# A change to a kernel

A Trainium2 kernel in raw Bass. Each change is traced through the code before it is run; then its result is given, and at the end why.

## The inputs

From the reference program:

~~~python
kernel_name = 'mk_vit_tower_d4_tok_img768_r4_b3973d'
~~~

The reference program's inputs, by name, type and shape:

~~~text
x: float32 [16, 3, 96, 96]
L0_tok_W: float32 [192, 768]
L0_tok_b: float32 [192]
L0_tok_pos: float32 [1, 36, 192]
L0_attn_W_attn: float32 [192, 576]
L0_attn_b_attn: float32 [576]
L0_attn_W_proj: float32 [192, 192]
L0_attn_b_proj: float32 [192]
L0_ffn_router_w: float32 [192, 8]
L0_ffn_router_b: float32 [8]
L0_ffn_w1: float32 [8, 192, 512]
L0_ffn_w2: float32 [8, 192, 512]
L0_ffn_w3: float32 [8, 512, 192]
L1_attn_qkv_w: float32 [576, 192]
L1_attn_proj_w: float32 [192, 192]
L1_attn_proj_b: float32 [192]
L1_ffn_qkv_w: float32 [192, 2304]
L1_ffn_qkv_b: float32 [2304]
L1_ffn_q_norm_w: float32 [64]
L1_ffn_q_norm_b: float32 [64]
L1_ffn_k_norm_w: float32 [64]
L1_ffn_k_norm_b: float32 [64]
L1_ffn_wg_w: float32 [192, 10]
L1_ffn_wg0_w: float32 [192, 2]
L1_ffn_wg1_w: float32 [192, 2]
L1_ffn_proj_w: float32 [768, 192]
L1_ffn_proj_b: float32 [192]
L2_attn_gamma: float32 [192]
L2_attn_beta: float32 [192]
L2_attn_w_qkv: float32 [192, 2304]
L2_attn_w_out: float32 [768, 192]
L2_attn_b_out: float32 [192]
L2_ffn_w_router: float32 [8, 192]
L2_ffn_expert_bias: float32 [8]
L2_ffn_Wg: float32 [8, 384, 192]
L2_ffn_Wu: float32 [8, 384, 192]
L2_ffn_Wd: float32 [8, 192, 384]
L2_ffn_sg: float32 [384, 192]
L2_ffn_su: float32 [384, 192]
L2_ffn_sd: float32 [192, 384]
L3_attn_Wq: float32 [192, 192]
L3_attn_bq: float32 [192]
L3_attn_Wk: float32 [192, 192]
L3_attn_bk: float32 [192]
L3_attn_Wv: float32 [192, 192]
L3_attn_bv: float32 [192]
L3_attn_Wo: float32 [192, 192]
L3_attn_bo: float32 [192]
L3_ffn_router_w: float32 [16, 192]
L3_ffn_w1: float32 [192, 3072]
L3_ffn_w2: float32 [3072, 192]
~~~

## The kernel

This version passes the check below. Parts that the changes do not touch are left out, as marked.

~~~python
from contextlib import ExitStack
import numpy as np
import concourse.bass as bass
from concourse import mybir
ALU = mybir.AluOpType
ACT = mybir.ActivationFunctionType
F32 = mybir.dt.float32
F32R = mybir.dt.float32r
BF16 = mybir.dt.bfloat16
X = mybir.AxisListType.X
B, N, C = 16, 36, 192
NC_ = 2
CR = (128, C - 128)
CB = (CR[0], CR[1] + 1)
TP = 96
NG = B * N // TP
TAU = 3
HB = 8
HN = HB * N
NB = N // TAU
TOKF = 768 // 128
VW = 64
# ... lines 23 to 27 left out
        self.name, self.hg, self.dim, self.slot, self.stride = name, heads_of_group, dim, slot, stride
        self.ng = 12 // heads_of_group
        self.fq = heads_of_group * dim
        self.fv = heads_of_group * slot
        self.rows = heads_of_group * stride
        self.tm, self.rope, self.qk_norm = token_major, rope, qk_norm
        self.mask, self.gated, self.double_ln = mask, gated, double_ln
        self.v0 = self.ng * 2 * self.fq
        self.width = self.v0 + self.ng * self.fv
        self.vparts = self.ng * self.fv // 384
        self.vpieces = 4 * self.vparts
        self.units = 2 * self.ng
        self.paired = dim == 16
        self.lag = 2 if qk_norm else 1 if token_major else 0
        self.txs = 3 if qk_norm else 2
        self.first_out = max(self.ng + self.lag + 4, self.units + 1 if token_major else 0)
    def unit(self, u):
        return u % self.ng, u // self.ng
class Moe:
    def __init__(self, name, slots, chunks, up, act, experts, topk, owner, lag):
        self.name, self.slots, self.chunks, self.up, self.act = name, slots, chunks, up, act
        self.experts, self.topk, self.owner, self.lag = experts, topk, owner, lag
        self.gated = {"l0f": 7, "l2f": 11, "l3f": 17}[name]
        self.rings = 1 if name == "l0f" else 2
        self.bank = 0 if up else 2
        self.per = chunks * 2
        self.units = slots * self.per
        self.width = chunks * 128 * (2 if up else 1)
# ... lines 56 to 62 left out
    def at(self, i):
# ... lines 64 to 66 left out
        half, slot, ch = n // (2 * self.chunks), n // self.chunks % 2, n % self.chunks
# ... lines 68 to 75 left out
        u, before = self.at(i), self.at(i - 1) if i else 0
        return i == 0 or (self.expert(u), self.unit(u)[1]) != (self.expert(before), self.unit(before)[1])
A0 = Attn("l0a", 3, 16, 32, N, True, rope=True, mask="causal")
A1 = Attn("l1f", 2, 64, 64, N, True, qk_norm=True, gated=True)
A2 = Attn("l2a", 2, 64, 64, N, False, double_ln=True)
A3 = Attn("l3a", 3, 16, 32, N, False, mask="band")
ATTNS = [A0, A1, A2, A3]
# ... lines 83 to 86 left out
MOES = [M0, M2, M3]
A0.then, A1.then, A2.then, A3.then = M0, None, M2, M3
UNIT0 = {a.name: sum(x.units for x in ATTNS[:i]) for i, a in enumerate(ATTNS)}
TM0 = {A0.name: 0, A1.name: A0.units}
V0 = {a.name: sum(2 * x.vpieces for x in ATTNS[:i]) for i, a in enumerate(ATTNS)}
# ... lines 92 to 96 left out
RING = 2
PARTS = 9
WG_ = 1024
GRP = 14
STAGES = [("attn", A0), ("moe", M0), ("grid", None), ("attn", A1), ("attn", A2), ("moe", M2), ("attn", A3), ("moe", M3)]
XT1_N = [2 * sum(1 for k, a in STAGES[:i] if a is not A2) for i in range(len(STAGES))]
XT0_N = [2 * sum(1 for k, a in STAGES[:i] if k != "attn" or a.tm) for i in range(len(STAGES))]
PADDED = [A0, A1, A3]
ROUTER = {"l0f": (0, 8), "l2f": (2, 8), "l3f": (3, 16)}
LN0 = [2 * i + 2 * sum(1 for k, a in STAGES[:i] if k == "attn" and a.double_ln) for i in range(len(STAGES))]
TAKEN = [2 * sum(1 for k, _ in STAGES[:i] if k == "attn") for i in range(len(STAGES) + 1)]
YN = [sum(1 for k, _ in STAGES[:i] if k != "moe") for i in range(len(STAGES) + 1)]
XV_N = {"l0a": 0, "l1f": 1, "l2a": 2, "l3a": 3}
# ... lines 110 to 121 stand in the diff
    n = slot_index(m, s)
    return max((i for i in range(n) if SLOTS[i][1] % RING == s % RING), default=None)
def slot_uses(m, s):
    return sum(SLOTS[i][1] % RING == s % RING for i in range(slot_index(m, s) + 1))
# ... lines 126 to 132 left out
def bass_vit_tower(nc, t, out):
    with ExitStack() as ctx:
# ... lines 135 to 139 left out
        def sem(name):
            return ctx.enter_context(nc.semaphore(name))
        PS = ctx.enter_context(nc.psum_tensor("PS", [128, 8, 512], F32))
# ... lines 143 to 157 left out
        MIX = sb("MIX", [128, NC_ * B * VW])
        XV = MIX[:, :].rearrange("k (c n) -> k c n", c=NC_)
# ... lines 160 to 164 left out
        mh = sb("mh", [128, 6])
# ... lines 166 to 177 left out
        wqkv = {"l0a": sb("wqkv_l0a", [128, NC_, A0.width])}
        W2L = over("W2L", [128, NC_, A2.width])
        wqkv["l1f"] = sb("wqkv_l1f", [128, NC_, A1.width])
# ... lines 181 to 204 left out
        DW = [sb("DW0", [128, 4, 2 * C], F32R)]
# ... lines 206 to 209 left out
        with ExitStack() as place:
            def sb1(name, shape, dt=F32):
                return place.enter_context(nc.sbuf_tensor(name, shape, dt))
            QB = [sb1(f"QB{r}", [128, HB, 128]) for r in range(2)]
            KS = [sb1(f"KS{r}", [128, HN]) for r in range(2)]
            VS = sb1("VS", [128, HB, 768])
# ... lines 216 to 256 left out
        AH = [sb(f"AH{r}", [128, HN], F32R) for r in range(PARTS)]
        AL = [sb(f"AL{r}", [128, HN], F32R) for r in range(PARTS)]
        S = {n: sem(n) for n in (
# ... lines 260 to 263 left out
            "tm_ready", "tm_square", "tm_taken", "tm_sum", "tm_rstd", "tm_done", "qk_ready", "q_sb", "k_sb", "v_ready", "v_sb",
            "s_ready", "s_taken", "e_ready", "p_sb", "pt_ready", "pt_sb", "o_ready", "o_sb", "y_ready",
            "bias_added", "y_taken", "qk_pads",
            "w2_hi", "w2_lo", "x2_made", "x2_hi",
            "logits", "gates_made", "gates_in", "r_shift", "r_tanh", "r_half", "r_square", "r_exp",
            "g_ready", "sg_ready", "a_ready", "am_ready", "ah_hi", "ah_lo", "w3_done",
            "gu_hi", "gu_lo", "dn_hi", "dn_lo",
            "comb_made", "ct_ready", "ct_sb", "cb_ready", "cb_sb0", "cb_sb1", "f_sb", "ysum_ready",
            "grid_ready", "grid_sb", "grid_s", "grid_e", "grid_o", "grid_turned", "grid_osb",
# ... lines 273 to 278 stand in the diff
        GQ = BIG[0:TP, :]
        GO = XN[:, :, :].rearrange("p g f -> p (g f)")
        GT = OT[0:64, 9 * C:18 * C]
        FIRST = CONSTS.index("bias0") + 1
        consts = [(dst[tuple(slice(None) for _ in dst.shape)], t[n]) for dst, n in zip(
            [cst, posb, bias[:, 0, :], mh, rope, masks, bias[:, 1:, :], gb, qn, ebias, *wr, sel], CONSTS)]
# ... lines 285 to 299 left out
        def grid_product(j):
            qkv = GQ.rearrange("p (j k f) -> p j k f", j=2, k=3)
# ... lines 302 to 304 left out
        def q_views(a, u, h):
            q = QB[u % 2][0:a.fq, :, h * a.stride:h * a.stride + N]
            if a.tm:
                return (q.rearrange("f b (n t) -> f b n t", t=TAU),
                        PS[0:a.fq, 0, 0:HN].rearrange("f (t b n) -> f b n t", t=TAU, b=HB))
            return q, PS[0:a.fq, 0, 0:HN].rearrange("f (b n) -> f b n", b=HB)
        block = ctx.enter_context(nc.Block())
        def tile(ap2, j, tau, width=TP):
            return ap2[:, HN * j + tau:HN * (j + 1):TAU]
        @block.sync
        def _(sp):
            for k in range(TOKF):
# ... lines 317 to 329 stand in the diff
                w, r, before = m.width, s % RING, slot_before(m, s)
                if before is not None:
                    sp.wait_ge(S["gu_hi"], 2 * (before + 1))
                    sp.wait_ge(S["gu_lo"], 2 * (before + 1))
                sp.dma_start(RG[r][:, 0, 0:w], t["gu_" + m.name][s, 0:128]).then_inc(gu_in[r], 16)
                for half in (0, 64):
                    sp.dma_start(RG[r][half:half + 64, 1, 0:w], t["gu_" + m.name][s, 128:C]).then_inc(gu_in[r], 16)
            def down_weights(m, s):
                r, before = s % RING, slot_before(m, s)
                if before is not None:
                    sp.wait_ge(S["dn_hi"], before + 1)
                    sp.wait_ge(S["dn_lo"], before + 1)
                sp.dma_start(RD[r][:, 0:m.chunks * C], t["wd_" + m.name][s]).then_inc(dn_in[r], 16)
# ... lines 343 to 349 left out
            for c in range(NC_):
                sp.dma_start(wg[0:CB[c], c, :], t[f"wg_{c}"]).then_inc(in_att["grid"], 16)
            sp.dma_start(wgp[:, :, :], t["wgp"]).then_inc(in_att["grid"], 16)
            qkv(A1)
            proj(A1)
            proj(A2)
            slots(M0, RING, M0.slots)
            slots(M2, 0, RING)
            sp.wait_ge(S["y_ready"], 2)
            qkv(A3)
            proj(A3)
            sp.wait_ge(S["gates_made"], 1)
            for hh in range(2):
# ... lines 363 to 370 stand in the diff
                    up_weights(M2, s + 1)
                down_weights(M2, s)
            up_weights(M3, 0)
# ... lines 374 to 377 left out
            for j in range(2):
                sp.wait_ge(S["h_out"], j + 1)
                sp.dma_start(out.rearrange("b n f -> (b n) f").rearrange("(j p t) f -> j p (t f)", j=2, t=TAU)[j],
                             H[:, TAU * j:TAU * (j + 1), :].rearrange("p t f -> p (t f)")).then_inc(S["out_written"], 16)
            sp.wait_ge(S["out_written"], 32)
        @block.tensor
        def _(pe):
            mm, tr = nc.tensor.matmul, nc.tensor.transpose
            def turn(k, j):
                moe = STAGES[k][0] == "moe" or STAGES[k][1] is A2
                for tau in range(TAU):
                    if tau == 0:
                        pe.wait_ge(S["ln_normed"], 2 * k + j + 1)
                    for c in range(NC_):
                        x = XN[:, TAU * j + tau, c * 128:c * 128 + CR[c]]
                        last = tr(PS[0:CR[c], 4 + 2 * j + c, tau * TP:(tau + 1) * TP], x, cst[0:TP, 0:TP])
                        if moe and c:
                            last = mm(PS[64:128, 5 + 2 * j, tau * TP:(tau + 1) * TP], x, cst[0:TP, 0:TP],
                                      start=True, stop=True)
                last.then_inc(S["ln_turned"], 1)
# ... lines 398 to 400 left out
            def wait_xv(a, j):
                pe.wait_ge(S["xv0_ready"], 2 * XV_N[a.name] + j + 1)
                pe.wait_ge(S["xv1_ready"], 2 * XV_N[a.name] + j + 1)
            def router(i, e, stage, j):
                wait_xt(stage, j)
                if j == 0:
                    pe.wait_ge(S["x_split"], 2 * MOES.index(STAGES[stage][1]) + 1)
# ... lines 408 to 411 left out
                if j == 1:
                    last.then_inc(S["logits"], 1)
# ... lines 414 to 416 left out
            def moe(m, stage):
                u0, mi = MU0[m.name], MOES.index(m)
                def hidden(u):
# ... lines 420 to 428 left out
                    for k in ((1, 0) if m.up else (0,)):
                        if m.up and u == 0 and k == 0:
                            pe.wait_ge(S["y_taken"], TAKEN[stage])
# ... lines 432 to 463 left out
                def down(i):
                    u = m.at(i)
                    s, j, ch = m.unit(u)
                    I = u0 + i
# ... lines 468 to 473 left out
                    W, hi, lo = DW[s % RING][:, ch], AH[I % PARTS][:, :], AL[I % PARTS][:, :]
# ... lines 475 to 480 left out
                    mm(FB(j, 1), both, lo, start=False, stop=final).then_inc(S["w3_done"], 1)
# ... lines 482 to 511 left out
                if stage + 1 < len(STAGES):
                    keep_clock(14, 0)
                    turn(stage + 1, 0)
                by_tokens(1)
# ... lines 516 to 528 stand in the diff
                        if a.qk_norm:
                            pe.wait_ge(S["tm_taken"], u)
                        else:
                            pe.wait_ge(S["tm_done"], TM0[a.name] + u)
                    if g == 0:
                        wait_xt(stage, j)
# ... lines 535 to 540 left out
                    last.then_inc(S["tm_ready"], 1)
                def split_products(o, pairs):
                    for n, (w, x) in enumerate(pairs):
                        last = mm(o, w, x, start=(n == 0), stop=(n == len(pairs) - 1))
                    return last
                def qk(u):
                    g, j = a.unit(u)
                    U = u0 + u
                    if a.tm:
                        pe.wait_ge(S["tm_done"], TM0[a.name] + u + 1)
# ... lines 551 to 555 left out
                    for k in range(2):
# ... lines 557 to 564 left out
                        elif a.paired:
                            wide = VW if k == 0 else a.fq
                            for r in range(2):
                                for c in range(NC_):
                                    off = (2 * g + k) * a.fq
                                    last = mm(PS[VW * r:VW * r + wide, k, 0:HN // 2].rearrange("f (b n) -> f b n", n=N),
                                              W[0:CB[c], c, off:off + wide], xv_half(c, j, CB[c])[:, r:HB:2, :],
                                              start=(c == 0), stop=(c == NC_ - 1))
                        elif a is A2:
                            o = (2 * g + k) * a.fq
                            pe.wait_ge(S["w2_lo"], w2_needed(o))
                            last = split_products(PS[:, k, 0:HN].rearrange("f (b n) -> f b n", b=HB), [
                                (w2_high(0, o, o + a.fq), x2(0, j)), (w2_high(0, o, o + a.fq), x2(1, j)),
                                (w2_low(0, o, o + a.fq), x2(0, j)), (w2_high(1, o, o + a.fq), x2(2, j)),
                                (w2_low(1, o, o + a.fq), x2(2, j))])
                        elif a.tm:
                            for tau in range(TAU):
                                last = tr(PS[0:a.fq, k, tau * TP:(tau + 1) * TP],
                                          TX[u % a.txs][:, (2 * tau + k) * a.fq:(2 * tau + k + 1) * a.fq],
                                          cst[0:TP, 0:TP])
                        else:
                            for c in range(NC_):
                                off = (2 * g + k) * a.fq
                                last = mm(PS[0:a.fq, k, 0:HN].rearrange("f (b n) -> f b n", b=HB), W[0:CB[c], c, off:off + a.fq],
                                          xv_half(c, j, CB[c]), start=(c == 0), stop=(c == NC_ - 1))
                    last.then_inc(S["qk_ready"], 1)
                def values(j, p):
                    pair, part = 4 * j + p // a.vparts, p % a.vparts
                    wait_xv(a, j)
                    if p >= 2:
                        pe.wait_ge(S["v_sb"], V0[a.name] + j * a.vpieces + p - 1)
                    if a is A2:
# ... lines 597 to 608 stand in the diff
                def scores(u):
                    U = u0 + u
                    pe.wait_ge(S["q_sb"], U + 1)
                    pe.wait_ge(S["k_sb"], U + 1)
                    if u == 0:
                        pe.wait_ge(S["v_sb"], V0[a.name] + a.vpieces)
# ... lines 615 to 627 left out
                def turn_probs(u):
                    U = u0 + u
# ... lines 630 to 632 left out
                    for i in range(HB // 2):
                        last = tr(PS[:, 4, i * 128:i * 128 + a.rows], PN[u % 2][0:a.rows, 2 * i:2 * i + 2, :],
                                  cst[0:a.rows, 0:a.rows])
                    last.then_inc(S["pt_ready"], 1)
# ... lines 637 to 644 stand in the diff
                    for b in range(HB):
                        i, r = b // 2, VW * (b % 2)
                        for h in range(a.hg):
                            last = mm(OB[a.slot * h:a.slot * (h + 1), b % 2, i * N:(i + 1) * N],
                                      VS[r:r + N, 4 * j + i, g * a.fv + h * a.slot:g * a.fv + (h + 1) * a.slot],
                                      PT[u % 2][r:r + N, i * 128 + h * a.stride:i * 128 + h * a.stride + N],
                                      start=True, stop=True)
                    last.then_inc(S["o_ready"], 1)
                def output(tiles, groups):
                    for t6 in tiles:
                        for g in groups:
# ... lines 656 to 663 stand in the diff
                for i in range(a.units + lag + 4):
                    if a.tm and i < a.units:
                        token_major(i)
                    if i == 0:
# ... lines 668 to 682 stand in the diff
                        output(range(TAU, NG - 1), range(a.ng - 2))
                    if late == 3:
                        output(range(NG - 1, NG), range(a.ng - 2))
                    if 0 <= i - lag - 3 < a.units:
# ... lines 687 to 701 stand in the diff
                output(range(TAU, NG), range(a.ng - 2, a.ng)).then_inc(S["y_ready"], 1)
            def grid_attention(stage):
                pe.wait_ge(in_att["grid"], 48)
                for i in range(NG):
                    j, ks = i // TAU, i % TAU
                    if i == 3:
                        turn(stage, 1)
                    if ks == 0:
                        wait_xt(stage, j)
# ... lines 711 to 718 left out
                for j in range(2):
# ... lines 720 to 733 left out
                    last.then_inc(S["y_ready"], 1)
# ... lines 735 to 757 left out
        def _(act):
            activation = nc.scalar.activation
            def x2_high(k, j):
                for c in range(NC_):
                    act.wait_ge(S["x2_made"], 2 * j + c + 1)
# ... lines 763 to 770 stand in the diff
                def copy(o, i):
                    return activation(o, i, ACT.Copy)
                act.wait_ge(S["ln_turned"], 2 * k + j + 1)
                if kind != "attn" or a.tm:
                    xt_copy(copy, 0, j, kind == "grid").then_inc(S["xt0_ready"], 1)
                if kind == "attn":
                    copy(xv_half(0, j, 128).rearrange("k b (m t) -> k t b m", t=TAU),
                         PS[:, 4 + 2 * j, 0:HN].rearrange("k (t b m) -> k t b m", t=TAU, b=HB)).then_inc(S["xv0_ready"], 1)
# ... lines 779 to 790 left out
            def up_high(m, s, part):
# ... lines 792 to 796 left out
                activation(WH[r][:, part, 0:m.width], RG[r][:, part, 0:m.width], ACT.Copy).then_inc(S["gu_hi"], 1)
            def down_high(m, s):
# ... lines 799 to 802 left out
                activation(DW[r][:, 0:m.chunks, 0:C], RD[r][:, 0:m.chunks * C].rearrange("p (k f) -> p k f", f=C),
                           ACT.Copy).then_inc(S["dn_hi"], 1)
            def moe(m, k):
                u0, mi = MU0[m.name], MOES.index(m)
                def gate(u):
# ... lines 808 to 813 left out
                    else:
                        if u >= 12 * m.rings:
                            act.wait_ge(S["ah_lo"], u0 + m.place(u - 12 * m.rings) + 1)
                        activation(af(m, u), PS[:, m.bank + u % 2, 0:HN], m.act).then_inc(S["a_ready"], 1)
                def high(i):
# ... lines 819 to 821 left out
                    else:
                        act.wait_ge(S["a_ready"], u0 + u + 1)
                    if I >= PARTS:
                        act.wait_ge(S["w3_done"], I - PARTS + 1)
                    activation(AH[I % PARTS][:, :], af(m, u), ACT.Copy).then_inc(S["ah_hi"], 1)
                def weights_turned():
                    act.wait_ge(S["ct_ready"], mi + 1)
                    e2 = 2 * m.experts
                    activation(CT[0:e2, :].rearrange("p (j n) -> p j n", j=2), PS[0:e2, 4:7:2, 0:HN],
                               ACT.Copy).then_inc(S["ct_sb"], 1)
                def spread(e):
                    act.wait_ge(S["cb_ready"], 16 * mi + 2 * e + 1)
                    activation(weight(m, e, 0), PS[:, 6, 0:HN], ACT.Copy).then_inc(cb_sb[0], 1)
# ... lines 835 to 858 left out
                for j in range(2):
                    act.wait_ge(S["w3_done"], u0 + m.half_end(j))
                    for part in range(2):
                        activation(summed(m, j, part), FB(j, part), ACT.Copy).then_inc(S["f_sb"], 1)
            def router_tanh(i, w):
                act.wait_ge(S["r_shift"], i + 1)
                activation(rl[0:TP, 1, 0:w], rl[0:TP, 0, 0:w], ACT.Tanh, scale=1.0 / 16).then_inc(S["r_tanh"], 1)
            def router_squares(i, w):
# ... lines 867 to 871 left out
                activation(x, x, ACT.Square, scale=4.0).then_inc(S["r_square"], 1)
                act.wait_ge(S["r_square"], n + 2)
                activation(x, x, ACT.Square).then_inc(S["r_exp"], 1)
            def router_exp(i, w, rows):
                act.wait_ge(S["r_shift"], i + 1)
                activation(rl[0:rows, 1, 0:w], rl[0:rows, 0, 0:w], ACT.Exp).then_inc(S["r_exp"], 1)
            def attention(a, stage):
                u0 = UNIT0[a.name]
                def keys(u):
# ... lines 881 to 889 left out
                    if a.paired:
                        if u == 0:
                            act.wait_ge(S["qk_pads"], PADDED.index(a) // 2 + 1)
# ... lines 893 to 901 left out
                    elif a.qk_norm:
                        activation(o, i, ACT.Identity, bias=qn[:, 3:4], scale=qn[:, 2:3]).then_inc(S["k_sb"], 1)
                    else:
                        activation(o, i, ACT.Copy).then_inc(S["k_sb"], 1)
                def queries(u):
                    U = u0 + u
                    if u == 0:
                        act.wait_ge(S["pads"], PADDED.index(a) + 1)
                    if U >= 2:
                        act.wait_ge(S["s_ready"], U - 1)
                    for h in range(a.hg):
                        if a.qk_norm:
                            o, i = q_views(a, u, h)
# ... lines 915 to 928 stand in the diff
                    act.wait_ge(S["s_taken"], U + 1)
                    e = ES[u % 2][0:a.rows, :]
                    activation(e, e, ACT.Exp).then_inc(S["e_ready"], 1)
                def probs_turned(u):
                    U = u0 + u
# ... lines 934 to 937 left out
                    activation(view(PT[u % 2][:, :]), view(PS[:, 4, :]), ACT.Copy).then_inc(S["pt_sb"], 1)
                def outs(u):
# ... lines 940 to 943 left out
                    activation(OT[0:a.fv, o:o + HN].rearrange("f (i r n) -> f r i n", i=4, r=2),
                               OB[0:a.fv, :, :].rearrange("f r (i n) -> f r i n", i=4), ACT.Copy).then_inc(S["o_sb"], 1)
                def square(u):
                    n = u + 1
                    act.wait_ge(S["tm_ready"], TM0[a.name] + n)
                    act.wait_ge(S["qk_ready"], u0 + u - 2)
                    activation(TX[u % a.txs][:, :], PSF[0:TP, 1024:1024 + TAU * 256], ACT.Copy).then_inc(S["tm_taken"], 1)
                    act.wait_ge(S["tm_taken"], n)
# ... lines 952 to 955 left out
                for i in range(a.units + lag + 4):
                    if a.qk_norm and i < a.units:
                        square(i)
# ... lines 959 to 976 stand in the diff
                    if 0 <= i - lag - 3 < a.units:
                        probs_turned(i - lag - 3)
                    if 0 <= i - lag - 4 < a.units:
                        outs(i - lag - 4)
# ... lines 981 to 989 stand in the diff
                        down_high(a.then, 0)
                    if a is A0 and i == 7:
                        activation(selr[:, :], sel[:, 0:24], ACT.Copy)
            def clear_pairs():
                zero = nhalf[:, 0:1].to_broadcast([128, HN])
                for r in range(2):
                    last = activation(KS[r][:, :], zero, ACT.Copy, scale=0.0)
                last.then_inc(S["qk_pads"], 1)
            def exponential(j):
                act.wait_ge(S["grid_s"], j + 1)
                e = sg1[:, 1, 0:108]
                activation(e, e, ACT.Exp, scale=0.25).then_inc(S["grid_e"], 1)
            def grid_attention(stage):
                for i in range(0, NG):
# ... lines 1004 to 1006 left out
                    activation(GQ[:, i * 576:(i + 1) * 576].rearrange("p (n w) -> p n w", n=2),
                               PS[0:TP, 2 * (i % 2):2 * (i % 2) + 2, 0:288], ACT.Copy).then_inc(S["grid_sb"], 1)
                    if i == NG - 2:
                        exponential(0)
                for j in range(2):
                    for g in range(TAU * j, TAU * (j + 1)):
                        act.wait_ge(S["grid_turned"], g + 1)
                        activation(GT[:, 3 * g * TP:3 * (g + 1) * TP], PS[0:64, 4 + g % 2, 0:3 * TP],
                                   ACT.Copy).then_inc(S["grid_osb"], 1)
# ... lines 1016 to 1037 left out
        def _(dve):
# ... lines 1039 to 1060 left out
            def evac_xt(k, kind, a, j):
                def copy(o, i):
                    return V.tensor_copy(o, i)
                if a is A2:
                    dve.wait_ge(S["ln_turned"], 2 * k + j + 1)
                    for c in range(NC_):
                        V.tensor_scalar(by_time(x2_full(c, j)), turned_by_time(j, c, 0, 128), gb[:, c:c + 1],
                                        gb[:, 2 + c:3 + c], ALU.mult, ALU.add).then_inc(S["x2_made"], 1)
                    for c in range(NC_):
                        dve.wait_ge(S["x2_made"], 2 * j + c + 1)
                        dve.wait_ge(S["x2_hi"], 2 * j + c + 1)
                        rows = slice(64 * c, 128)
                        V.tensor_tensor(x2(1 + c, j)[rows], x2_full(c, j)[rows], x2(2 * c, j)[rows].bitcast(F32),
                                        ALU.subtract).then_inc(S[f"xv{c}_ready"], 1)
                    return
                dve.wait_ge(S["ln_turned"], 2 * k + j + 1)
                xt_copy(copy, 1, j, kind == "grid").then_inc(S["xt1_ready"], 1)
                if kind == "attn":
                    dve.wait_ge(S["xt1_ready"], XT1_N[k] + j + 1)
                    V.tensor_copy(xv_half(1, j, CB[1]), XT[0:CB[1], 1, HN * j:HN * (j + 1)].rearrange("k (b n) -> k b n", b=HB)
                                  ).then_inc(S["xv1_ready"], 1)
            def layer_norm(k, j, parts=(0, 1, 2)):
                kind, a = STAGES[k]
                double = kind == "attn" and a.double_ln
                n = LN0[k] + (2 if double else 1) * j
                if 0 in parts:
                    if j == 1 and kind == "moe":
                        split_x(a, 0)
                    stream(k, j)
                    if double:
                        statistics(n, H, j)
                if double and 1 in parts:
                    link(normalised(n, H, j))
                n, src = (n + 1, XN) if double else (n, H)
                if 1 in parts:
                    statistics(n, src, j)
                if 2 in parts:
                    normalised(n, src, j).then_inc(S["ln_normed"], 1)
            def rotate(a, u):
                u0, f2 = UNIT0[a.name], TAU * 2 * a.fq
# ... lines 1101 to 1103 left out
                if u >= 2:
                    dve.wait_ge(S["qk_ready"], u0 + u - 1)
                dve.wait_ge(S["tm_ready"], TM0[a.name] + u + 1)
# ... lines 1107 to 1111 left out
                V.tensor_tensor(TX[u % a.txs][:, 0:2 * TAU * VW].rearrange("p (n x) -> p n x", x=VW)[:, :, 0:a.fq],
                                T2[:, f2:2 * f2].rearrange("p (n x) -> p n x", x=a.fq),
                                t2.rearrange("p (n x) -> p n x", x=a.fq), ALU.add).then_inc(S["tm_done"], 1)
            def first_rotation(a):
                dve.wait_ge(S["in_const"], 16 * (len(consts) - FIRST))
                for h in range(2):
                    V.tensor_scalar(qs[:, 2 * h:2 * h + 1], qn[:, 0:1], mh[:, 3 + h:4 + h], None, ALU.mult)
                    last = V.tensor_scalar(qs[:, 2 * h + 1:2 * h + 2], qn[:, 1:2], mh[:, 3 + h:4 + h], None, ALU.mult)
                link(last)
                rotate(a, 0)
            def second_half_in(k):
# ... lines 1123 to 1132 stand in the diff
                    evac_xt(k, kind, a, 1)
            def w2_split(n):
                dve.wait_ge(S["w2_hi"], n + 1)
                c, lo, hi = W2[n]
                V.tensor_tensor(w2_low(c, lo, hi), wqkv["l2a"][:, c, lo:hi], w2_high(c, lo, hi).bitcast(F32),
                                ALU.subtract).then_inc(S["w2_lo"], 1)
            def up_low(m, s, part):
                r = s % RING
                dve.wait_ge(S["gu_hi"], 2 * slot_index(m, s) + part + 1)
                V.tensor_tensor(WL[r][:, part, 0:m.width], RG[r][:, part, 0:m.width],
                                WH[r][:, part, 0:m.width].bitcast(F32), ALU.subtract).then_inc(S["gu_lo"], 1)
# ... lines 1144 to 1186 left out
            def router_shift(m):
                r, e = ROUTER[m.name]
                dve.wait_ge(S["logits"], r + 1)
                logits = PS[0:TP, 4, 0:NG * e].rearrange("p (g e) -> p g e", g=NG)
# ... lines 1191 to 1245 left out
            def centre(n):
                c, g = n // A1.ng, n % A1.ng
                if n == 0:
                    dve.wait_ge(in_att["l1f"], 48)
# ... lines 1250 to 1257 left out
            def moe(m, k):
                u0, mi = MU0[m.name], MOES.index(m)
                def product(u):
                    U = u0 + u
                    dve.wait_ge(S["sg_ready"], SG0[m.name] + u + 1)
                    if u >= 12 * m.rings:
                        dve.wait_ge(S["ah_lo"], u0 + m.place(u - 12 * m.rings) + 1)
                    V.tensor_tensor(af(m, u), SG[u % 2][:, :], PS[:, 2 + u % 2, 0:HN], ALU.mult).then_inc(S["a_ready"], 1)
                def weigh(i):
                    u = m.at(i)
                    dve.wait_ge(S["a_ready"], u0 + u + 1)
                    dve.wait_ge(S["cb_ready"], 16 * mi + m.run(i) + 1)
                    V.tensor_tensor(af(m, u), af(m, u), PS[:, m.run(i) % 2, 0:HN], ALU.mult).then_inc(S["am_ready"], 1)
# ... lines 1271 to 1319 left out
            def stream(k, j):
# ... lines 1321 to 1328 left out
                elif kind == "moe":
                    dve.wait_ge(S["ysum_ready"], 2 * MOES.index(a) + j + 1)
                    g, pair, third = TAU * j, PS[0:TP, 4 + 2 * j, 0:2 * C], PS[0:TP, 5 + 2 * j, 0:C]
# ... lines 1332 to 1346 left out
                else:
                    dve.wait_ge(S["y_ready"], 2 * y + j + 1)
# ... lines 1349 to 1353 left out
                    if kind == "attn":
                        last.then_inc(S["y_taken"], 1)
                        dve.wait_ge(S["y_taken"], TAKEN[k - 1] + j + 1)
# ... lines 1357 to 1361 left out
            def gate_shift():
                dve.wait_ge(S["logits"], 2)
                logits = PS[:, 0, 0:HB * GRP].rearrange("p (g e) -> p g e", g=HB)
# ... lines 1365 to 1386 left out
            def attention(a, stage):
                u0 = UNIT0[a.name]
                def normalised_heads(u):
                    dve.wait_ge(S["tm_rstd"], u + 1)
                    dve.wait_ge(S["tm_taken"], u + 1)
                    tx = TX[u % a.txs][:, 0:TAU * 2 * a.fq].rearrange("p (h d) -> p h d", d=64)
                    V.tensor_tensor(tx, tx, ssq[:, 2, :].unsqueeze(2).to_broadcast([TP, 12, 64]),
                                    ALU.mult).then_inc(S["tm_done"], 1)
                def mean_square(u):
                    dve.wait_ge(S["tm_square"], u + 1)
                    link(V.tensor_reduce(ssq[:, 0, :], T2[:, :].rearrange("p (h d) -> p h d", d=64), X, ALU.add))
                    V.tensor_scalar(ssq[:, 1, :], ssq[:, 0, :], 1.0 / 64, EPS, ALU.mult, ALU.add).then_inc(S["tm_sum"], 1)
                def queries(u):
                    U = u0 + u
# ... lines 1401 to 1412 stand in the diff
                def shift(u):
                    U = u0 + u
                    dve.wait_ge(S["s_ready"], U + 1)
# ... lines 1416 to 1427 left out
                def norm(u):
                    U = u0 + u
                    dve.wait_ge(S["e_ready"], U + 1)
                    e = ES[u % 2][0:a.rows, :].rearrange("p (b k) -> p b k", b=HB)
                    tot, inv = sm[0:a.rows, 1, :], sm[0:a.rows, 2, :]
                    link(V.tensor_reduce(tot, e, X, ALU.add))
                    link(V.reciprocal(inv, tot))
                    if a.gated:
                        g, j = a.unit(u)
                        if u == 0:
                            dve.wait_ge(S["gates_in"], 64)
                        pairs = inv.rearrange("p (i r) -> p r i", r=2)
                        link(V.tensor_tensor(pairs, pairs, GH[:, :, g, 4 * j:4 * (j + 1)], ALU.mult))
                    if u == 0 and a in PADDED:
                        dve.wait_ge(S["pads"], PADDED.index(a) + 1)
                    if U >= 2:
# ... lines 1444 to 1479 stand in the diff
                    dve.wait_ge(S["grid_sb"], 3 * j + 3)
                    prod, q, k = grid_product(j)
                    link(V.tensor_tensor(prod.rearrange("p (q k f) -> p q k f", q=3, k=3), q, k, ALU.mult))
                    sc = sg1[:, 0, 0:108]
# ... lines 1484 to 1528 left out
        def _(pool):
# ... lines 1530 to 1549 left out
            for i, (kind, arg) in enumerate(STAGES):
# ... lines 1551 to 1568 left out
                elif arg.up:
                    mi, u0 = MOES.index(arg), MU0[arg.name]
                    for n_ in range(arg.units):
# ... lines 1572 to 1575 left out
                        pool.wait_ge(S["a_ready"], u0 + u + 1)
                        pool.wait_ge(cb_sb[j], 8 * mi + e + 1)
                        G.tensor_tensor(af(arg, u), af(arg, u), weight(arg, e, j), ALU.mult).then_inc(S["am_ready"], 1)
# ... lines 1579 to 1582 left out
def layouts(a):
# ... lines 1584 to 1595 left out
    def attn(at, wq, wk, wv, wo, bq, bk, bv):
# ... lines 1597 to 1655 left out
    mh = z(128, 6)
# ... lines 1657 to 1685 left out
~~~

## The check

Each version is built for the chip and then run in the instruction-level simulator with its race detector on. The run must end, and the outputs must be finite and agree with the reference within bounds. A version can fail by a data race, a semaphore race, a deadlock, NaN or inf, wrong values, a read of memory that it has not written, or a refusal by the build. The simulator fills memory that was never written with NaN and refuses most reads of bytes that still belong to an earlier tile. The race detector takes semaphore waits and drains, with what follows from them, as order. Queue order serves between TensorE's matmuls and transposes, except in the row-tile case below; on another engine it does not order a compute instruction's write after an earlier compute instruction's read, whatever the distance. It also counts as data races, when nothing orders them, two engines on one PSUM bank and 32-partition quadrant, reads included; two matmuls from different row tiles of one tiling mode into one bank and quadrant; and two Pool instructions in which different Q7 cores both read or both write the same 16 partitions, the cores being counted from each operand's start partition. A wait on an engine's compute instruction covers its earlier compute instructions. Most reads of SBUF or PSUM bytes last written under another tensor's name are refused, padding included.

## Change 1, to the kernel above

~~~diff
--- before.py
+++ after.py
@@ -110,12 +110,15 @@
 CONSTS = ["ident", "posb", "bias0", "mh", "rope", "masks", "bias", "gb", "qn", "ebias", "wr0", "wr1", "wr2", "wr3", "sel"]
 def pieces(a, i):
     n = 4 if a.tm else 3
+    i -= 4 if a is A2 else 0
     return range(a.vpieces * (i - 1) // n, a.vpieces * i // n) if 1 <= i <= n else ()
-W2 = [(0, 1536, 2304), (1, 1536, 2304), (0, 0, 768), (1, 0, 768), (0, 768, 1536), (1, 768, 1536)]
+def value_bank(a, j, p):
+    return (2 if a is A2 and j else 4 + 2 * j) + p % 2
+W2 = [(0, 1536, 2304), (1, 1536, 2304), (1, 0, 768), (0, 0, 768), (0, 768, 1536), (1, 768, 1536)]
 def w2_needed(col):
     return next(2 * (i // 2 + 1) for i, (_, lo, hi) in enumerate(W2) if lo <= col < hi)
 def second_half(stage, a):
-    return {A0: 3, A1: 4, A2: 7, A3: 3}[a]
+    return {A0: 3, A1: 4, A2: None, A3: 3}[a]
 def slot_index(m, s):
     return MS0[m.name] + s
 def slot_before(m, s):
@@ -273,6 +276,7 @@
             "dve_step", "pool_step",
         )}
         in_att = {n: sem("in_att_" + n) for n in ("l0a", "grid", "l1f", "l2a", "l3a")}
+        in_w2 = [sem(f"in_w2_{k}") for k in range(3)]
         in_patch = [sem(f"in_patch{k}") for k in range(TOKF)]
         gu_in, dn_in = [S["gu_in0"], S["gu_in1"]], [S["dn_in0"], S["dn_in1"]]
         cb_sb = [S["cb_sb0"], S["cb_sb1"]]
@@ -317,13 +321,12 @@
                 sp.dma_start(WTOK[:, k, :], t["wtok"][:, k, :]).then_inc(in_patch[k], 16)
                 sp.dma_start(BIG[:, k * B * N:(k + 1) * B * N], t["patch"][:, k, :]).then_inc(in_patch[k], 16)
             def qkv(a):
-                if a is A2:
-                    sp.dma_start(wqkv[a.name][:, 0, :], t["wqkv_l2a_0"]).then_inc(in_att[a.name], 16)
-                    for half in (0, 64):
-                        sp.dma_start(wqkv[a.name][half:half + 64, 1, :], t["wqkv_l2a_1"][0:64]).then_inc(in_att[a.name], 16)
-                    return
                 for c in range(NC_):
                     sp.dma_start(wqkv[a.name][0:CB[c], c, :], t[f"wqkv_{a.name}_{c}"]).then_inc(in_att[a.name], 16)
+            def second_weights(n, lo, hi):
+                sp.dma_start(wqkv["l2a"][:, 0, lo:hi], t["wqkv_l2a_0"][:, lo:hi]).then_inc(in_w2[n], 16)
+                for half in (0, 64):
+                    sp.dma_start(wqkv["l2a"][half:half + 64, 1, lo:hi], t["wqkv_l2a_1"][0:64, lo:hi]).then_inc(in_w2[n], 16)
             def proj(a):
                 sp.dma_start(wp[a.name][:, :, :], t["wp_" + a.name]).then_inc(in_att[a.name], 16)
             def up_weights(m, s):
@@ -363,8 +366,10 @@
                 for par in range(2):
                     sp.dma_start(GH[N * hh:N * (hh + 1), par], GP[VW * par:VW * par + N, hh]).then_inc(S["gates_in"], 16)
             sp.wait_ge(S["v_ready"], V0["l2a"])
-            sp.wait_ge(S["tm_ready"], TM0["l1f"] + A1.units)
-            qkv(A2)
+            second_weights(0, A2.v0, A2.width)
+            for n in range(2):
+                sp.wait_ge(S["tm_ready"], TM0["l1f"] + 9 + 3 * n)
+                second_weights(1 + n, 768 * n, 768 * (n + 1))
             up_weights(M2, RING)
             for s in range(RING, M2.slots):
                 if s + 1 < M2.slots:
@@ -516,13 +521,14 @@
             def attention(a, stage):
                 u0 = UNIT0[a.name]
                 W, P2 = wqkv[a.name], wp[a.name]
-                def gate_logits():
-                    wait_xv(a, 1)
-                    for i in range(HB):
+                def gate_logits(pairs):
+                    if 4 in pairs:
+                        wait_xv(a, 1)
+                    for i in pairs:
                         for c in range(NC_):
                             last = mm(PS[:, 0, i * GRP:(i + 1) * GRP], XV[0:CB[c], c, 2 * i * VW:2 * (i + 1) * VW],
                                       wr[1][0:CB[c], c, :], start=(c == 0), stop=(c == NC_ - 1))
-                    last.then_inc(S["logits"], 1)
+                    return last
                 def token_major(u):
                     g, j = a.unit(u)
                     if u >= 1:
@@ -597,12 +603,12 @@
                         lo, rows = a.v0 + 384 * part, slice(2 * pair * VW, 2 * (pair + 1) * VW)
                         hi = lo + 384
                         pe.wait_ge(S["w2_lo"], w2_needed(lo))
-                        last = split_products(PS[:, 4 + 2 * j + p % 2, 0:384], [
+                        last = split_products(PS[:, value_bank(a, j, p), 0:384], [
                             (x2(0, None)[:, rows], w2_high(0, lo, hi)), (x2(1, None)[:, rows], w2_high(0, lo, hi)),
                             (x2(0, None)[:, rows], w2_low(0, lo, hi)), (x2(2, None)[:, rows], w2_high(1, lo, hi)),
                             (x2(2, None)[:, rows], w2_low(1, lo, hi))])
                     for c in range(0 if a is A2 else NC_):
-                        last = mm(PS[:, 4 + 2 * j + p % 2, 0:384], XV[0:CB[c], c, 2 * pair * VW:2 * (pair + 1) * VW],
+                        last = mm(PS[:, value_bank(a, j, p), 0:384], XV[0:CB[c], c, 2 * pair * VW:2 * (pair + 1) * VW],
                                   W[0:CB[c], c, a.v0 + 384 * part:a.v0 + 384 * (part + 1)],
                                   start=(c == 0), stop=(c == NC_ - 1))
                     last.then_inc(S["v_ready"], 1)
@@ -637,8 +643,10 @@
                 def mix(u):
                     U = u0 + u
                     pe.wait_ge(S["pt_sb"], U + 1)
+                    if u == (a.ng if a is A2 else 0):
+                        pe.wait_ge(S["v_sb"], V0[a.name] + 2 * a.vpieces)
                     if u == 0:
-                        pe.wait_ge(S["v_sb"], V0[a.name] + 2 * a.vpieces)
+                        wait_xv(a, 1)
                     if u >= 1:
                         pe.wait_ge(S["o_sb"], U)
                     g, j = a.unit(u)
@@ -656,8 +664,8 @@
                             last = mm(Y(t6), tile(OT[0:a.fv, g * B * N:(g + 1) * B * N], t6 // TAU, t6 % TAU), P2[:, g, :],
                                       start=(g == 0 and t6 % TAU != 1), stop=(g == a.ng - 1), skip_group_check=True)
                     return last
-                lag = a.lag
-                pe.wait_ge(in_att[a.name], 64 if a is A2 else 48)
+                lag, wide = a.lag, a.ng == 6
+                pe.wait_ge(in_att[a.name], 16 if a is A2 else 48)
                 pe.wait_ge(S["in_const"], 16 * (len(consts) - FIRST))
                 if a.gated:
                     pe.wait_ge(S["centred"], 1)
@@ -668,15 +676,36 @@
                         for p in range(a.vpieces):
                             if p == second_half(stage, a):
                                 turn(stage, 1)
-                            if a.gated and p == 6:
-                                gate_logits()
                             values(0, p)
+                            if a.gated and p < 4:
+                                gate_logits((p,))
+                            if a.gated and p >= 6:
+                                last = gate_logits((2 * p - 8, 2 * p - 7))
+                                if p == 7:
+                                    last.then_inc(S["logits"], 1)
+                    if a is A2 and i == 3:
+                        turn(stage, 1)
                     for p in pieces(a, i):
                         values(1, p)
                     if 0 <= i - lag < a.units:
                         qk(i - lag)
+                    n = i - lag - a.units
+                    if wide and n == 0:
+                        output(range(2, TAU), range(a.ng)).then_inc(S["y_ready"], 1)
                     if 0 <= i - lag - 1 < a.units:
                         scores(i - lag - 1)
+                    if n == (-2 if wide else 0):
+                        pe.wait_ge(S["o_sb"], u0 + a.ng)
+                        pe.wait_ge(S["v_sb"], V0[a.name] + 2 * a.vpieces)
+                        if a.qk_norm:
+                            pe.wait_ge(S["tm_taken"], a.units)
+                        elif a.tm:
+                            pe.wait_ge(S["tm_done"], TM0[a.name] + a.units)
+                        last = output(range(1 if wide else TAU), range(a.ng))
+                        if not wide:
+                            last.then_inc(S["y_ready"], 1)
+                    if wide and n == -1:
+                        output(range(1, 2), range(a.ng))
                     late = i - lag - a.units
                     if late == 2:
                         pe.wait_ge(S["o_sb"], u0 + a.units - 2)
@@ -687,15 +716,6 @@
                         turn_probs(i - lag - 3)
                     if 0 <= i - lag - 4 < a.units:
                         mix(i - lag - 4)
-                    if i == a.first_out:
-                        pe.wait_ge(S["o_sb"], u0 + a.ng)
-                        if a.qk_norm:
-                            pe.wait_ge(S["tm_taken"], a.units)
-                        elif a.tm:
-                            pe.wait_ge(S["tm_done"], TM0[a.name] + a.units)
-                        output(range(1), range(a.ng))
-                    if i == a.first_out + 1:
-                        output(range(1, TAU), range(a.ng)).then_inc(S["y_ready"], 1)
                 pe.wait_ge(S["s_taken"], u0 + a.units)
                 turn(stage + 1, 0)
                 pe.wait_ge(S["o_sb"], u0 + a.units)
@@ -763,8 +783,13 @@
                     activation(x2(2 * c, j), x2_full(c, j), ACT.Copy).then_inc(S["x2_hi"], 1)
             def w2_split(n):
                 if n == 0:
-                    act.wait_ge(in_att["l2a"], 64)
+                    act.wait_ge(in_w2[0], 48)
+                if n == 2:
+                    act.wait_ge(in_w2[1], 48)
+                if n == 3:
                     act.wait_ge(S["tm_sum"], A1.units)
+                if n == 4:
+                    act.wait_ge(in_w2[2], 48)
                 c, lo, hi = W2[n]
                 activation(w2_high(c, lo, hi), wqkv["l2a"][:, c, lo:hi], ACT.Copy).then_inc(S["w2_hi"], 1)
             def evac_xt(k, kind, a, j):
@@ -915,14 +940,17 @@
                             last = activation(o, i, ACT.Identity, bias=qs[:, 2 * h + 1:2 * h + 2], scale=qs[:, 2 * h:2 * h + 1])
                         else:
                             rows = VW + a.fq
-                            o = QB[u % 2][0:rows, 0:HB // 2, h * N:(h + 1) * N].rearrange("f i (m t) -> f t i m", t=TAU)
-                            last = activation(o, PS[0:rows, 0, 0:HN // 2].rearrange("f (t i m) -> f t i m", t=TAU, m=NB), ACT.Copy,
-                                              scale=mh[0:rows, h:h + 1])
+                            o, i = QB[u % 2][0:rows, 0:HB // 2, h * N:(h + 1) * N], PS[0:rows, 0, 0:HN // 2]
+                            if a.tm:
+                                o, i = o.rearrange("f i (m t) -> f t i m", t=TAU), i.rearrange("f (t i m) -> f t i m", t=TAU, m=NB)
+                            else:
+                                i = i.rearrange("f (i n) -> f i n", n=N)
+                            last = activation(o, i, ACT.Copy, scale=mh[0:rows, h:h + 1])
                     last.then_inc(S["q_sb"], 1)
                 def vals(j, p):
                     act.wait_ge(S["v_ready"], V0[a.name] + j * a.vpieces + p + 1)
                     o = 384 * (p % a.vparts)
-                    activation(VS[:, 4 * j + p // a.vparts, o:o + 384], PS[:, 4 + 2 * j + p % 2, 0:384],
+                    activation(VS[:, 4 * j + p // a.vparts, o:o + 384], PS[:, value_bank(a, j, p), 0:384],
                                ACT.Copy).then_inc(S["v_sb"], 1)
                 def exps(u):
                     U = u0 + u
@@ -959,18 +987,17 @@
                     if i == 0:
                         for p in range(a.vpieces):
                             if p == second_half(stage, a):
-                                if a is A2:
-                                    x2_high(stage, 1)
-                                else:
-                                    evac_xt(stage, "attn", a, 1)
+                                evac_xt(stage, "attn", a, 1)
                             vals(0, p)
-                            if a.gated and p == 7:
-                                router_exp(1, HB * GRP, 128)
+                    if a is A2 and i == 4:
+                        x2_high(stage, 1)
                     for p in pieces(a, i):
                         vals(1, p)
+                    if a.gated and i == 1:
+                        router_exp(1, HB * GRP, 128)
                     if 0 <= i - lag < a.units:
                         keys(i - lag)
-                        if a.tm:
+                        if a is not A2:
                             queries(i - lag)
                     if 0 <= i - lag - 1 < a.units:
                         exps(i - lag - 1)
@@ -981,9 +1008,8 @@
                     if a is A1 and i == a.units:
                         gaps = X2H[:, :, :].rearrange("p c (b n) -> p (c b) n", n=VW)[:, :, N:]
                         activation(gaps, nhalf[:, 0:1].unsqueeze(2).to_broadcast([128, NC_ * B, VW - N]), ACT.Copy, scale=0.0)
-                    if a is A1 and i >= a.units + lag + 1:
-                        for n in range(2):
-                            w2_split(2 * (i - a.units - lag - 1) + n)
+                    if a is A1 and i in (8, 9, 11, 13, 15, 16):
+                        w2_split((8, 9, 11, 13, 15, 16).index(i))
                     if a.then and 4 <= i < 6:
                         up_high(a.then, 0, i - 4)
                     if a.then and i == 6:
@@ -1123,10 +1149,9 @@
                 kind, a = STAGES[k]
                 if kind != "moe":
                     evac_xt(k, kind, a, 0)
-                for part in range(3):
-                    layer_norm(k, 1, (part,))
-                    if a is A2 and part < 2:
-                        w2_split(2 + part)
+                if a is A2:
+                    return
+                layer_norm(k, 1)
                 if a is A0:
                     first_rotation(a)
                 if kind != "moe":
@@ -1401,12 +1426,7 @@
                     dve.wait_ge(S["qk_ready"], U + 1)
                     if U >= 2:
                         dve.wait_ge(S["s_ready"], U - 1)
-                    rows = VW + a.fq
-                    for h in range(a.hg if a.paired else 0):
-                        last = V.tensor_scalar(QB[u % 2][0:rows, 0:HB // 2, h * N:(h + 1) * N],
-                                               PS[0:rows, 0, 0:HN // 2].rearrange("f (i n) -> f i n", n=N),
-                                               mh[0:rows, h:h + 1], None, ALU.mult)
-                    for h in range(0 if a.paired else a.hg):
+                    for h in range(a.hg):
                         o, i = q_views(a, u, h)
                         last = V.tensor_scalar(o, i, mh[0:a.fq, 3 + h:4 + h], None, ALU.mult)
                     last.then_inc(S["q_sb"], 1)
@@ -1444,36 +1464,44 @@
                         dve.wait_ge(S["pt_ready"], U - 1)
                     V.tensor_tensor(PN[u % 2][0:a.rows, :, 0:N], e, inv.unsqueeze(2).to_broadcast([a.rows, HB, N]),
                                     ALU.mult).then_inc(S["p_sb"], 1)
-                lag = a.lag
+                lag, wide = a.lag, a.ng == 6
                 for i in range(a.units + lag + 4):
+                    if a is A2 and i == 4:
+                        evac_xt(stage, "attn", a, 1)
                     if a.qk_norm and 1 <= i <= a.units:
                         normalised_heads(i - 1)
                     if a.qk_norm and i < a.units:
                         mean_square(i)
                     if a.rope and 1 <= i < a.units:
                         rotate(a, i)
-                    if not a.tm and 0 <= i - lag < a.units:
+                    if a is A2 and 0 <= i - lag < a.units:
                         queries(i - lag)
+                    tail = wide and i >= a.units + lag
+                    if tail and 0 <= i - lag - 2 < a.units:
+                        norm(i - lag - 2)
+                    part = i - lag - a.units - (0 if wide else 1)
+                    if wide and 0 <= part < 3:
+                        if a is A1 and part == 2:
+                            w2_split(3)
+                        layer_norm(stage + 1, 0, (part,))
                     if 0 <= i - lag - 1 < a.units:
                         shift(i - lag - 1)
                     if a.gated and i < 3:
                         (gate_shift, gate_choice, gate_weights)[i]()
-                    if 0 <= i - lag - 2 < a.units:
+                    if not tail and 0 <= i - lag - 2 < a.units:
                         norm(i - lag - 2)
                     if a.then and 5 <= i < 7:
                         up_low(a.then, 0, i - 5)
                     if a.then and i == 7:
                         down_low(a.then, 0)
-                    part = i - a.first_out - 2
-                    if a is A1 and part >= 1:
-                        w2_split(part - 1)
-                    if 0 <= part < 3:
+                    if not wide and 0 <= part < 3:
                         layer_norm(stage + 1, 0, (part,))
-                    if a is A2 and i == 0:
-                        for n in range(4, 6):
-                            w2_split(n)
-                for part in range(a.units + lag + 4 - a.first_out - 2, 3):
-                    layer_norm(stage + 1, 0, (part,))
+                    if a is A1 and i in (9, 10, 12):
+                        w2_split((9, 10, 12).index(i))
+                    if a is A2 and i < 3:
+                        layer_norm(stage, 1, (i,))
+                        if i < 2:
+                            w2_split(4 + i)
             def grid_attention():
                 qkv = GQ.rearrange("p (j k f) -> p j k f", j=2, k=3)
                 for j in range(2):
~~~

### Trace

1. Hunks in order.
 - `pieces` shifts A2's second value half by 4. `value_bank` puts A2's j=1 values in banks 2/3. `W2` swaps entries 2 and 3. `second_half` is None for A2.
 - New semaphores `in_w2[0..2]`. `second_weights` loads wqkv["l2a"] in three column blocks, 3 DMAs of 16 each. `tm_ready` thresholds are TM0["l1f"] + 9 and TM0["l1f"] + 12.
 - `gate_logits(pairs)` is split, bank 0. `mix` splits its `v_sb` wait and adds `wait_xv(a, 1)`.
 - PE: `in_att["l2a"]` threshold is 16; A2's `turn(stage, 1)` moves to i == 3; the first `output` moves, in thirds for `wide` (A1, A2).
 - ACT: `w2_split` waits and places; `router_exp` at i == 1; `queries` runs on ACT for paired A3; A2's `x2_high(stage, 1)` at i == 4.
 - DVE: `second_half_in` returns early for A2; `layer_norm(stage, 1, ...)` moves into A2's iterations 0..2; `evac_xt` for j=1 at i == 4; `norm` and `layer_norm(stage + 1, 0)` are reordered.

2. Second weights. Each `second_weights` call adds 16*3 = 48, matching `act.wait_ge(in_w2[n], 48)`. `in_att["l2a"]` now counts only `proj(A2)`, so 16 fits. Block 0 holds columns 1536..2304 for W2[0], W2[1]; block 1 holds 0..768 for W2[2], W2[3]; block 2 holds the rest. `w2_split` on ACT waits at n = 0, 2, 4, so each block is covered before its first read. What W2H overlays is in lines left out.

3. Counts of w2 splits. ACT in A1 does n = 0..5 at i = 8, 9, 11, 13, 15, 16; the loop reaches 17. DVE does 0, 1, 2 at i = 9, 10, 12, then 3 when `part == 2`, i = 16, then 4, 5 in A2 at i = 0, 1. `w2_lo` therefore reaches 4 before A2 starts. `w2_needed(0)` = 4 and `w2_needed(768)` = 6. qk(0) needs only 4; group 3 (o = 768) is first used at u = 3, after DVE's i = 1. This closes.

4. A1's moved output. n == -2 is i = 12. `o_sb` u0+6 needs mix(5), issued at i = 2+4+5 = 11. `tm_taken` 12 needs token_major(11), issued at i = 11. `v_sb` V0+16 needs pieces at i = 1..4. All are earlier on PE. Y(0) at i = 12, Y(1) at 13, Y(2) with `y_ready` at 14: Y(0)'s start=True precedes Y(1)'s start=False. DVE at i = 14 runs norm(10), whose exps(10) needs shift(10) from i = 13, then waits `y_ready`. No cycle here.

5. Gate logits. p = 0..3 give pairs 0..3; p = 6 gives 4, 5; p = 7 gives 6, 7, and `logits` increments once. The pair 4 call waits `wait_xv(a, 1)`, after `turn(stage, 1)` at p == 4. ACT issues its copy at p == 4 too, so this closes.

6. Which banks hold Y? Three tiles of 192 fp32 are 576 columns, more than 512, so each half takes two banks. Y(0..2) waits for `tm_taken`/`tm_done`, and the token-major product is read at `PSF[0:TP, 1024:...]`, bank 2 on; qk is still using 0/1 at n == -2. So Y(0..2) is in banks 2/3. The second half is produced from late == 2, while bank 4 holds turned probabilities and the two OB banks are being filled by mix. `moe` confirms the remainder: its product into bank 0 (u == 0, k == 0) waits `y_taken` TAKEN[stage], while k == 1 into bank 2 has no such wait. Y(3..5) is in banks 0/1. The `Y` definition itself is left out.

7. Who orders A2's qk behind the read of A1's Y(3..5)? That read is `stream(4, 1)`, in part 0 of `layer_norm(stage, 1, ...)`. Before, DVE ran it in `second_half_in`, and PE's `turn(stage, 1)` at p == 7 of the first value loop waited `ln_normed` 2*4+2 = 10. qk(0) came after that, so it was covered.

8. After: `second_half(stage, a)` is None, so PE at i = 0 runs values(0, 0..7) in banks 4/5, then `qk(0)` into banks 0 and 1. `turn(stage, 1)`, with `ln_normed` 10, comes only at i == 3. The earlier `ln_normed` 9 comes from `normalised(n, src, 0)`, which precedes `stream(4, 1)` on DVE. `v_sb`, `xv*_ready` for j=0, and `w2_lo` 4 also precede it.

9. DVE side: `second_half_in` does `evac_xt(k, kind, a, 0)` and returns. Then at i = 0 `queries(0)` runs `dve.wait_ge(S["qk_ready"], U + 1)`, and only at the end of the iteration comes `layer_norm(stage, 1, (0,))`, whose stream reads banks 0/1. By that place qk(0), with start=True in both banks, has replaced Y(3..5).

10. Is the read at least free of a race? ACT's `keys(0)` reads bank 1 after `qk_ready`; DVE's stream reads Y in bank 1 after the same semaphore. DVE at i = 0 has no shift and so no wait reaching `k_sb`. Two engines on one bank and quadrant are then unordered, a conflict the Trainium skill's PSUM page counts even for read against read. In addition, PE at i = 1 writes qk(1) into banks 0/1; `q_sb` comes from `queries(0)`, ahead of the stream on DVE, so it cannot cover the stream's read.

11. Could lines left out of `qk` wait `y_taken`? The printed consumers are moe and DVE itself. Such a wait would hang, as DVE's stream sits behind `queries(0)`; it would not rescue the version. The printed lines show no such wait.

12. Remaining places. A2's values j=1 use banks 2/3 at i = 5..7: A1's Y(0..2) there was read before `ln_normed` 9, and the output at n == -2 (i = 10) waits `v_sb` V0+16. `turn(4, 1)` at i == 3 fills banks 6/7; `mix(0)` at i = 4 waits `wait_xv(a, 1)`. DVE and ACT evacuate at their i == 4, before those needs. A3's queries on ACT write through `o` of shape (f, i, n), matching `i`; bank 0 is now read by ACT, the same engine as keys.

13. Weighing: the moved second-half layer norm of A2 loses the order between A1's late projection in banks 0/1 and A2's q/k products. Values there would be wrong too, but the unordered accesses of steps 8 to 10 are met first under the detector. Forecast: a data race on PSUM banks 0/1 between DVE's stream read and PE's qk or ACT's keys read; a hang is the lesser possibility.

Verdict before the run: it fails with a data race (chance of passing: 12 in 100).

### Result

The version failed with a data race.

~~~text
PsumBankConflict: PSUM bank conflict (core 0): PE WRITE(PS) and the earlier DVE READ(PS) both use PSUM bank 0, partitions 0-31, and nothing orders them: the earlier instruction is DVE instruction #436 and engine PE is only synchronized with DVE instructions through #435.
Prior Instruction I-8929 : DVE TensorTensor wait:S[bias_added]>=2 out=[dt.float32@H_set+576:[[1152, 96], [1, 384]]] in=[dt.float32@PS_set:[[4096, 96], [1, 384]], dt.float32@H_set+576:[[1152, 96], [1, 384]]] op=AluOpType.add 
Current Instruction I-2305 :  PE Matmult out=[dt.float32@PS_set:[[4096, 128], [1, 14]]] in=[dt.float32@wr1_set:[[28, 128], [1, 14]], dt.float32@MIX_set:[[2048, 128], [1, 128]]] start_tensor_calc=True stop_tensor_calc=False tile_size=(128, 128) tile_position=(0, 0) 
~~~

## Trying a fix

The current PE matmul writes 14 columns of bank 0 from wr1 and MIX: `gate_logits` in A1. The earlier DVE #436 reads bank 0 into H+576 = 3*192, A1's second-half `stream`; PE is synchronized through #435. `gate_logits((p,))` for p < 4 runs before `turn(stage, 1)` at p == 4, whose `ln_normed` wait covered that read when all pairs ran at p == 6. Step 5 missed this. The pairs must follow the turn; `2 * p - 8` already yields 0 to 7 for p = 4 to 7. Steps 7 to 10 show the same slip in A2: likely banks 0/1 again. There DVE must stream before `queries(0)`, and PE must wait `y_taken` 4 before `qk(0)`; a wait alone would hang.

~~~diff
--- before.py
+++ after.py
@@ -678,10 +678,10 @@
                                 turn(stage, 1)
                             values(0, p)
-                            if a.gated and p < 4:
-                                gate_logits((p,))
-                            if a.gated and p >= 6:
+                            if a.gated and p >= 4:
                                 last = gate_logits((2 * p - 8, 2 * p - 7))
                                 if p == 7:
                                     last.then_inc(S["logits"], 1)
+                    if a is A2 and i == 0:
+                        pe.wait_ge(S["y_taken"], TAKEN[stage])
                     if a is A2 and i == 3:
                         turn(stage, 1)
@@ -1151,4 +1151,5 @@
                     evac_xt(k, kind, a, 0)
                 if a is A2:
+                    layer_norm(k, 1, (0,))
                     return
                 layer_norm(k, 1)
@@ -1500,5 +1501,6 @@
                         w2_split((9, 10, 12).index(i))
                     if a is A2 and i < 3:
-                        layer_norm(stage, 1, (i,))
+                        if i > 0:
+                            layer_norm(stage, 1, (i,))
                         if i < 2:
                             w2_split(4 + i)
~~~

All eight gate pairs now follow the wait for `ln_normed` 8, and `logits` still rises once. In A2, `y_taken` reaches TAKEN[4] = 4 from the stream before DVE's loop, so PE can pass and both Y banks are read first. Besides `bias_added`, that stream needs only PE work already issued. The risks are the left-out statistics lines and the overlays of the second weights, which no run has reached yet; neither looks likely to break. Chance of passing: 77 in 100.

The patched version passed the check.

The run confirms that the patched version passes; it was not run on a chip. The A1 hunk cures the reported race and gives up gate pairs before the turn. No run tested the A2 hunks alone; their banks rest on the left-out `Y`. The `y_taken` wait stands after A2's `values(0, p)` loop and ahead of `qk(0)`, so it does not hold those values, which use banks 4/5. "needs only PE work already issued" guesses at left-out lines of `stream`.

## Why change 1 failed

The deciding rule is in the message and the Trainium skill's PSUM page: two engines must not be unordered on one bank and quadrant. Before the change, the layer norm wait in `turn(stage, 1)` stood ahead of every gate product. `wait_xv(a, 0)` alone reaches only instructions before the read. A chip could be harmed, depending on timing: overlap raises `PSUM_COLLISION`, and an early write replaces columns still to be read.

The trace in hindsight. The outcome was reached by a wrong cause: the trace blamed A2's `qk(0)`. The deciding miss is step 5, "so this closes": it checked the call with pair 4 and passed over pairs 0 to 3.

Step 13, "are met first under the detector", is false: A1, stage 3, comes before A2, stage 4.

Steps 7 to 10 give a likely second fault of the same kind, which no run showed and which rests on the left-out `Y` and the left-out lines of `qk`. The patched version closes that path too. Step 11 correctly saw that the wait alone would hang. Step 6 inferred banks 0/1 because `Y` is left out; the message confirms bank 0 for the grid stage's second half, not for A1's.

To carry over. When matmuls into a shared PSUM bank are moved earlier in a stage, find the previous stage's last read of that bank and check that a wait reaching it still precedes the first moved matmul, not only the later ones.
